# A change to a kernel

A Trainium2 kernel in Tile for eight cores. Each change is traced through the code before it is run; then its result is given, and at the end why.

## The inputs

From the reference program:

~~~python
kernel_name = 'mk_sandwich_d1_jaxref_r4_9863d5'
~~~

The reference program's inputs, by name, type and shape, before any split over the cores:

~~~text
L0_attn_hidden_states: bfloat16 [2, 2048, 1024]
L0_attn_w_qkv: bfloat16 [1536, 1024]
L0_attn_b_qkv: bfloat16 [1536]
L0_attn_w_dense: bfloat16 [1024, 1024]
L0_attn_b_dense: bfloat16 [1024]
L0_ffn_W_base: bfloat16 [1024, 1024]
L0_ffn_b_base: bfloat16 [1024]
L0_ffn_W_router: bfloat16 [8, 1024]
L0_ffn_A: bfloat16 [8, 16, 1024]
L0_ffn_B: bfloat16 [8, 1024, 16]
~~~

## The kernel

This version passes the check below. Parts that the changes do not touch are left out, as marked.

~~~python
import functools
import itertools
import numpy as np
import ml_dtypes
from concourse import mybir
import concourse.bass as bass
from concourse.masks import make_identity
ACT = mybir.ActivationFunctionType
ALU = mybir.AluOpType
F32 = mybir.dt.float32
BF = mybir.dt.bfloat16
# ... lines 12 to 18 stand in the diff
        "L0_attn_hidden_states": ("core_a", None, None),
        "L0_attn_w_qkv": (None, ALL8),
        "L0_attn_w_dense": (None, ("core_a", "core_b")),
        "L0_ffn_W_base": (None, ALL8),
        "L0_ffn_W_router": (None, ALL8),
# ... lines 24 to 49 left out
def kernel(tc, ins, outs):
# ... lines 51 to 70 left out
    with (
        tc.tile_pool(name="const", bufs=1) as cst,
        tc.tile_pool(name="wts", bufs=1) as wts,
        tc.tile_pool(name="work", bufs=2) as wk,
        tc.tile_pool(name="pp", bufs=4) as ppool,
        tc.tile_pool(name="small", bufs=3) as sm,
        tc.tile_pool(name="psS", bufs=2, space=bass.MemoryType.PSUM) as psS,
        tc.tile_pool(name="psV", bufs=2, space=bass.MemoryType.PSUM) as psV,
        tc.tile_pool(name="psO", bufs=1, space=bass.MemoryType.PSUM) as psO,
    ):
        WKV = wts.tile([128, 8, 512], BF, name="WKV")
# ... lines 82 to 88 left out
        with tc.collective(replica_groups=G, shared_outs=shared, sems=22) as cc:
            sems = list(cc.sems)
            def bcast(dst, src, pattern, acq):
                s = sems.pop(0)
                inc = cc.remote_dma_broadcast_einops(dst, src, remote_sem=s, repeat=pattern)
                cc.wait_inc(s, inc, acquire=[acq])
            warm_in = cst.tile([1, 8], F32, name="warm_in")
            ctab = cst.tile([128, 320], BF, name="ctab")
            ident, perm, cmask = ctab[:, 0:128], ctab[:, 128:256], ctab[:, 256:320]
# ... lines 98 to 136 left out
                nc.gpsimd.memset(iota8[:, e : e + 1], float(e))
            nc.gpsimd.memset(KGv[:, :, 0, :], 0.0)
            def banks(*tags):
                turn = itertools.cycle(tags)
                def get(dt_, n):
                    tag = next(turn)
                    t_ = (psV if tag == "acc" else psO).tile([128, 512], F32, tag=tag, name="p_" + tag)
                    return t_[:].bitcast(dt_)[:, :n] if dt_ != F32 else t_[:, :n]
                return get
            bank_a, bank_b, bank_all = banks("oA"), banks("oB"), banks("oA", "oB", "acc", "acc")
            def stage(n):
                return wk.tile([128, 1288], BF, tag="stage", name="stage", bufs=3)[:, :n]
            order = tc.manual_schedule()
            order.__enter__()
            def warm(n):
                ps = psS.tile([128, 1024], F32, tag="S", name="warm")
                for _ in range(n):
                    nc.tensor.matmul(ps[:, 0:320], lhsT=ident, rhs=ctab[:], start=True, stop=True)
            ptw = [None, None]
            for e in (1, 0):
                ptw[e] = psS.tile([128, 1024], F32, tag="S", name="ptw")[:].bitcast(BF)[:, 0:1024]
                for n in range(8):
                    nc.tensor.transpose(ptw[e][:, n * 96 : n * 96 + 96], w_nat[:, 2 * n + e, :], ident[0:96, 0:96])
# ... lines 160 to 163 left out
            bcast(WKV[:], mkv, "R p c -> S p R c", WKV[:])
            mq = stage(1024)
            mqv = mq.rearrange("p (h b k d) -> p h b k d", h=2, b=4, k=4)
            for h in range(2):
# ... lines 168 to 171 left out
                bcast(wq, mq[:, h * 512 : h * 512 + 512], "R p c -> S p R c", wq)
# ... lines 173 to 184 left out
            pt = bank_a(BF, 1024)
# ... lines 186 to 199 left out
            def stats():
                return sm.tile([128, 2, 6], F32, tag="st", name="st")
            def moments(st):
                mv = sm.tile([128, 2], F32, tag="mv", name="mv")
                nc.vector.bn_aggr(out=mv[:], in_=st[:].rearrange("p a b -> p (a b)"))
                return mv[:, 0:1], rstd_of(mv)
# ... lines 206 to 223 left out
            class Rope:
                def __init__(self, dst3, ps, bias_cols, nblk, t, act):
                    self.dst3, self.ps, self.nblk, self.t = dst3, ps, nblk, t
                    self.qb = wk.tile([128, 512], BF, tag="qb", name="qb")[:, : 128 * nblk]
                    if act:
                        for b in range(nblk):
                            blk = slice(b * 128, b * 128 + 128)
# ... lines 231 to 233 left out
                    else:
                        nc.vector.tensor_tensor(
                            out=self.blocks(self.qb),
                            in0=self.blocks(ps),
                            in1=bias_cols.unsqueeze(2).broadcast_to([128, nblk, 128]),
                            op=ALU.add,
# ... lines 240 to 242 left out
                def turn(self):
                    nblk = self.nblk
                    nc.tensor.matmul(self.ps, lhsT=perm, rhs=self.qb, start=True, stop=True)
                    t1 = wk.tile([128, 512], BF, tag="t1", name="t1")[:, : 128 * nblk]
                    t2 = wk.tile([128, 512], BF, tag="t2", name="t2")[:, : 128 * nblk]
                    cos = rope[:, self.t, 0].unsqueeze(1).broadcast_to([128, nblk, 128])
                    sin = rope[:, self.t, 1].unsqueeze(1).broadcast_to([128, nblk, 128])
                    nc.vector.tensor_tensor(out=self.blocks(t1), in0=self.blocks(self.qb), in1=cos, op=ALU.mult)
                    nc.vector.tensor_tensor(out=self.blocks(t2), in0=self.blocks(self.ps), in1=sin, op=ALU.mult)
                    four = lambda a: a.rearrange("p (b j q) -> p b j q", b=nblk, j=2)
                    nc.vector.tensor_tensor(out=self.dst3, in0=four(t1), in1=four(t2), op=ALU.add)
            VGf = VG[:, :, :, :].rearrange("r b p f -> (r b) p f")
            src_dv, src_sp = [], []
            for r in range(4):
                for eng, c, b4, dst in ((nc.vector, c_dv, b4_dv, src_dv), (nc.sync, c_sp, b4_sp, src_sp)):
                    if r == 0:
                        dst.append(eng.snap((b4 + c) * 9 + 1))
                    else:
                        dst.append(eng.snap((b4 + (c + r) % 4) * 9 + (c + r) // 4))
            is3 = nc.sync.snap((c_sp + 1) // 4)
            row3 = nc.sync.snap((b4_sp + 3) * 9)
            xnT, Kd, Vd = [], {}, {}
# ... lines 265 to 284 stand in the diff
                for h in range(2):
                    for k in range(8):
                        nc.tensor.matmul(
                            bank[:, h * 128 : h * 128 + 128],
                            lhsT=WKV[:, k, h * 128 : h * 128 + 128],
                            rhs=xT[:, k, :],
# ... lines 291 to 297 stand in the diff
                    turn = Rope(kdst3, bank[:, 0:256], biasT[:, 8:10], 2, t, act)
                vps = ps(F32, 256) if act else bank[:, 256:512]
# ... lines 300 to 308 stand in the diff
                    turn = Rope(kdst3, bank[:, 0:256], biasT[:, 8:10], 2, t, act)
                kdst = KGv[:, :, 1 + 2 * t : 3 + 2 * t, :].rearrange("p r b f -> p r (b f)")
                ksend = lambda: bcast(kdst, kown[:].rearrange("p j h q -> p (j h q)"), "R p f -> S p R f", kdst)
                if act:
                    ksend()
                vown = wk.tile([128, 8, 33], BF, tag="vown", name="vown")
                nc.gpsimd.memset(vown[:, :, 32:33], 1.0)
                vsrc = vps.rearrange("p (k d) -> p k d", k=8)
                if act:
# ... lines 318 to 329 stand in the diff
                vd = wts.tile([128, 2, 2, 264], BF, name="Vd%d" % t)
                for r in range(4):
                    nc.vector.tensor_copy(out=kd[:, :, :, r, :], in_=KG[:, bass.ds(src_dv[r] + 2 * t, 2)])
                    nc.sync.dma_start(
                        out=vd[(r % 2) * 64 : (r % 2) * 64 + 64, :, r // 2, :],
                        in_=VGf[bass.ds(src_sp[r] + 2 * t, 2)].rearrange("b p f -> p b f"),
                    )
                for i in range(2):
                    Kd[2 * t + i] = kd[:, i]
                    Vd[2 * t + i] = vd[:, i]
                if t < 2:
                    nc.vector.tensor_copy(
                        out=KX[:, :, t, :],
                        in_=KG[:, bass.ds((b4_dv + 3) * 9 + 2 + 2 * t, 1)].rearrange("p b h k -> p (b h) k"),
                    )
                todo = (
                    ((VX56[0:64], row3 + is3 * 2), (VX56[64:128], row3 + 2), (VX7[0:64], row3 + 2)),
                    ((VX7[64:128], row3 + is3 * 4),),
                )
                for dst, off in todo[t] if t < 2 else ():
                    nc.sync.dma_start(out=dst, in_=VGf[bass.ds(off, 1)].rearrange("b p f -> (b p) f"))
# ... lines 351 to 353 left out
            def load_tail():
                wd_nat = nat["wd_nat"] = wts.tile([128, 8, 2, 64], BF, name="wd_nat")
                h2_sp = nc.sync.snap(pid_sp % 2)
                wdv = w_dense[:, :].rearrange("(n p) (k h d) -> h p n k d", p=128, k=2, h=2)
                for k in range(2):
                    nc.sync.dma_start(
                        out=wd_nat[:, :, k, :], in_=wdv[bass.ds(h2_sp, 1), :, :, k].rearrange("h p n d -> (h p) n d")
                    )
                wb_nat = nat["wb_nat"] = wts.tile([128, 8, 128], BF, name="wb_nat")
                nc.sync.dma_start(out=wb_nat[:], in_=W_base[:, :].rearrange("(n p) d -> p n d", p=128))
                a_nat = nat["a_nat"] = wts.tile([128, 128], BF, name="a_nat")
                nc.sync.dma_start(out=a_nat[:], in_=A_in[:, :, :].rearrange("e r d -> (e r) d"))
                r_nat = nat["r_nat"] = wts.tile([8, 128], BF, name="r_nat")
                nc.sync.dma_start(out=r_nat[:], in_=W_router[:, :])
                bb_nat = nat["bb_nat"] = wts.tile([128, 8, 16], BF, name="bb_nat")
                nc.sync.dma_start(out=bb_nat[:], in_=B_in[:, :, :].rearrange("e o r -> o e r"))
                nc.sync.dma_start(out=bd_b[:], in_=b_dense[:].rearrange("(o f) -> o f", o=1).broadcast_to([128, 1024]))
                nc.sync.dma_start(out=bb_b[:], in_=b_base[:].rearrange("(o f) -> o f", o=1).broadcast_to([128, 1024]))
            def tail_weights(ps):
                yield ("gap", 4)
                wd_nat, wb_nat, a_nat, r_nat, bb_nat = (nat[k] for k in ("wd_nat", "wb_nat", "a_nat", "r_nat", "bb_nat"))
                md = stage(1024)
                pt = ps(BF, 1024)
                for n in range(8):
                    nc.tensor.transpose(
                        pt[:, n * 128 : n * 128 + 128], wd_nat[:, n].rearrange("p k d -> p (k d)"), ident
                    )
                nc.vector.tensor_copy(out=md, in_=pt)
                yield 0.5
                bcast(WD[:], md, "R p f -> S p R f", WD[:])
                yield ("gap", 1)
                mf = stage(1288)
                pt = ps(BF, 1024)
                for n in range(8):
                    nc.tensor.transpose(pt[:, n * 128 : n * 128 + 128], wb_nat[:, n], ident)
                nc.vector.tensor_copy(out=mf[:, 0:1024], in_=pt)
                yield 0.5
                yield ("gap", 1)
                pt = ps(BF, 1024)
                nc.tensor.transpose(pt[:, 0:128], a_nat[:], ident)
                nc.tensor.transpose(pt[:, 128:136], r_nat[:], ident[0:8, 0:8])
                nc.tensor.transpose(pt[:, 136:264], bb_nat[:].rearrange("p e r -> p (e r)"), ident)
                nc.vector.tensor_copy(out=mf[:, 1024:1288], in_=pt[:, 0:264])
                yield 0.2
                bcast(WF[:], mf, "R p f -> S p R f", WF[:])
# ... lines 399 to 409 stand in the diff
                    c0 = (h * 4 + blk) * 128
                    for k in range(8):
                        nc.tensor.matmul(
                            bank[:, blk * 128 : blk * 128 + 128],
                            lhsT=WQ[:, k, c0 : c0 + 128],
                            rhs=xnT[t][:, k, :],
# ... lines 416 to 427 stand in the diff
            def attention(slots, maxima=None):
                todo = []
                step = 0
                def flush(upto):
                    while todo and todo[0][0] <= upto:
                        todo.pop(0)[1]()
                for j in slots:
                    t, jj = j // 2, j % 2
                    if jj == 0:
                        ctxT[t] = wk.tile([128, 8, 128], BF, tag="ctxT", name="ctxT", bufs=4)
                    yield ("slot", j)
                    mrow = maxima(j) if maxima is not None else None
                    for u in range(2):
                        tiles = [(j, 0), (j, 1)] + [(i, a) for i in range(max(0, j - 3), j) for a in range(2)]
                        if j == 5 or j == 7:
                            tiles.append("x")
                        if j == 6:
                            tiles.append("x6")
                        grp = Group(j, u, len(tiles))
                        diag = None
                        for n, tl in enumerate(tiles):
                            if tl == "x6" and mrow is None:
                                part = (PX[u][64:128], VX56[64:128])
                            else:
                                part = scores(j, u, tl, mrow)
                                step += 1
                            last = n == len(tiles) - 1
                            if n == 0:
                                diag = part
                            else:
                                todo.append((step + 2, functools.partial(grp.weigh, *part)))
                            if last:
                                todo.append((step + 2, functools.partial(grp.weigh, *diag)))
                                todo.append((step + 2, grp.normalise))
                                todo.append((step + 4, grp.transpose))
                            flush(step)
                            yield None
                flush(step + 9)
            def scores(j, u, tl, mrow):
                t, jj = j // 2, j % 2
# ... lines 468 to 473 stand in the diff
                    krows = slice(64, 128)
                last = mrow is None
                for h in range(2):
                    for bk in range(2):
                        r = 2 * u + bk
                        rows = slice(32 * r, 32 * r + 32)
                        o = S[:, bk * 512 + h * 256 : bk * 512 + h * 256 + 256]
                        rhs = q[rows, jj, h].rearrange("p b q -> p (b q)")
                        if tl == "x" and j == 5 or tl == "x6":
                            mine = slice(64, 128) if tl == "x6" else slice(0, 64)
                            nc.tensor.matmul(o[mine], lhsT=KX[rows, h, 0, :], rhs=rhs, start=True, stop=last)
                            if mrow is None:
                                rhs6 = QT[3][rows, 0, h].rearrange("p b q -> p (b q)")
                                nc.tensor.matmul(o[64:128], lhsT=KX[rows, h, 0, :], rhs=rhs6, start=True, stop=True)
                        elif tl == "x":
                            nc.tensor.matmul(
                                o, lhsT=KX[rows, h].rearrange("p n k -> p (n k)"), rhs=rhs, start=True, stop=last
                            )
                        else:
                            i, a = tl
                            lk = Kd[i][rows, h, 2 * a : 2 * a + 2, :].rearrange("p r k -> p (r k)")
                            nc.tensor.matmul(o, lhsT=lk, rhs=rhs, start=True, stop=last)
                        if mrow is not None:
                            for p in range(2):
                                g = bk * 4 + h * 2 + p
                                nc.tensor.matmul(
                                    S[krows, g * 128 : g * 128 + 128],
                                    lhsT=SEL[0][:, g, krows],
                                    rhs=mrow[u][:],
# ... lines 503 to 534 left out
            class Group:
# ... lines 536 to 538 left out
                def weigh(self, P, V):
# ... lines 540 to 542 left out
                    for h in range(2):
                        for bk in range(2):
                            kv = 4 * h + 2 * self.u + bk
                            for p in range(2):
                                c0 = bk * 512 + h * 256 + p * 128
                                nc.tensor.matmul(
                                    self.acc[:, h * 4 + bk * 2 + p, :],
                                    lhsT=P[:, c0 : c0 + 128],
                                    rhs=V[:, kv * 33 : kv * 33 + 33],
# ... lines 552 to 563 left out
                def transpose(self):
                    t, jj = self.j // 2, self.j % 2
                    pt = self.bank[:, 264:392].bitcast(BF)
                    cf = self.cn[:].rearrange("p g d -> p (g d)")
                    for h in range(2):
                        nc.tensor.transpose(pt[:, h * 128 : h * 128 + 128], cf[:, h * 128 : h * 128 + 128], ident)
                    dst = ctxT[t][:].rearrange("p (h u e) t -> p u h e t", h=2, u=2)[:, self.u]
                    nc.vector.tensor_copy(
# ... lines 572 to 578 stand in the diff
                for u in range(2):
                    mneg = sm.tile([128, 8], F32, tag="mneg", name="mneg")
                    for bk in range(2):
                        rows = slice(32 * (2 * u + bk), 32 * (2 * u + bk) + 32)
                        for h in range(2):
                            for p in range(2):
                                g = bk * 4 + h * 2 + p
                                lq = QT[t][rows, jj, h, 2 * p : 2 * p + 2, :].rearrange("p e q -> p (e q)")
                                S = psS.tile([128, 1024], F32, tag="S", name="S")
                                win = list(range(max(0, j - 3), j + 1))
                                for n, i in enumerate(win):
                                    o = S[:, n * 256 : n * 256 + 256]
# ... lines 591 to 593 left out
                                    if i == j:
                                        nc.tensor.matmul(
                                            o[:, 0:64], lhsT=ident, rhs=cmask, start=False, stop=True, skip_group_check=True
                                        )
                                m2 = sm.tile([128, 2], F32, tag="m2", name="m2")
                                nc.vector.tensor_reduce(
                                    out=m2[:, 0:1], in_=S[:, 0 : 256 * len(win)], axis=mybir.AxisListType.X, op=ALU.max
                                )
                                if j >= 5:
                                    n0, vm = {5: (1, VMX[:, 0:64]), 6: (1, VMX[:, 64:128]), 7: (2, VMX[:, 128:256])}[j]
                                    o = bank_a(F32, 64 * n0)
# ... lines 605 to 615 left out
                    pt = bank_b(BF, 128)
# ... lines 617 to 621 left out
            def route(hp):
                lg = sm.tile([128, 136], F32, tag="lg", name="lg", bufs=2)
                nc.vector.tensor_copy(out=lg[:], in_=hp)
                mx = sm.tile([128, 8], F32, tag="mx", name="mx")
                ix = sm.tile([128, 8], mybir.dt.uint32, tag="ix", name="ix")
                nc.vector.max_with_indices(mx[:], ix[:], lg[:, 128:136])
                df = sm.tile([128, 1], F32, tag="df", name="df")
                nc.vector.tensor_tensor(out=df[:], in0=mx[:, 1:2], in1=mx[:, 0:1], op=ALU.subtract)
                ee = sm.tile([128, 1], F32, tag="ee", name="ee")
                nc.gpsimd.tensor_tensor(out=ee[:], in0=euler[:], in1=df[:], op=ALU.pow)
                ixf = sm.tile([128, 2], F32, tag="ixf", name="ixf")
                nc.vector.tensor_copy(out=ixf[:], in_=ix[:, 0:2])
                yield ("gap", 2)
                ep = sm.tile([128, 1], F32, tag="ep", name="ep")
                nc.vector.tensor_scalar(out=ep[:], in0=ee[:], scalar1=1.0, scalar2=0.5, op0=ALU.add, op1=ALU.mult)
                ww = sm.tile([128, 2], F32, tag="ww", name="ww")
                nc.vector.reciprocal(out=ww[:, 0:1], in_=ep[:])
                nc.vector.tensor_tensor(out=ww[:, 1:2], in0=ww[:, 0:1], in1=ee[:], op=ALU.mult)
                g1 = sm.tile([128, 8], F32, tag="g1", name="g1")
                g2 = sm.tile([128, 8], F32, tag="g2", name="g2")
                for g, n in ((g1, 0), (g2, 1)):
                    nc.vector.tensor_scalar(
                        out=g[:], in0=iota8[:], scalar1=ixf[:, n : n + 1], scalar2=ww[:, n : n + 1],
                        op0=ALU.is_equal, op1=ALU.mult,
                    )
                nc.vector.tensor_tensor(out=g1[:], in0=g1[:], in1=g2[:], op=ALU.add)
                hw = sm.tile([128, 128], BF, tag="hw", name="hw", bufs=2)
                nc.vector.tensor_tensor(
                    out=hw[:].rearrange("p (e r) -> p e r", e=8),
                    in0=lg[:, 0:128].rearrange("p (e r) -> p e r", e=8),
                    in1=g1[:].unsqueeze(2).broadcast_to([128, 8, 16]),
                    op=ALU.mult,
                )
                return hw
            def post(t, fin, ps_):
                y = wk.tile([128, 1024], BF, tag="y", name="y")
                st = stats()
                for n in range(2):
                    ps = ps_(F32, 512)
# ... lines 661 to 667 stand in the diff
                mr = moments(st)
                yield ("gap", 2)
                yn = wk.tile([128, 1024], BF, tag="yn", name="yn")
                scaled(yn[:], y[:], mr)
                x1 = wk.tile([128, 1024], BF, tag="x1", name="x1")
                nc.vector.tensor_tensor(out=x1[:], in0=yn[:], in1=xt[:, t, :], op=ALU.add)
                yield ("gap", 1)
                st = stats()
                for n in range(2):
                    nc.vector.bn_stats(out=st[:, n, :], in_=x1[:, half(n)])
                mr = moments(st)
                yield ("gap", 3)
                xn = wk.tile([128, 1024], BF, tag="xn", name="xn")
                scaled(xn[:], x1[:], mr)
                yield ("gap", 2)
                xT = wk.tile([128, 8, 128], BF, tag="x1T", name="x1T")
                transposed(xT[:], xn[:], ps_(BF, 1024))
                yield 0.5
                yield ("gap", 2)
                hp = ps_(F32, 136)
# ... lines 688 to 700 stand in the diff
                    ps = ps_(F32, 512)
# ... lines 702 to 708 stand in the diff
                    yield 0.22
                    yield ("gap", 1)
                mr = moments(st)
                yield ("gap", 2)
                yn = wk.tile([128, 1024], BF, tag="yn", name="yn")
                scaled(yn[:], y2[:], mr)
                fin.append(wk.tile([128, 1024], BF, tag="fin", name="fin"))
                nc.vector.tensor_tensor(out=fin[0][:], in0=yn[:], in1=x1[:], op=ALU.add)
            def post_last(t, fin, between):
                ps_all = banks("acc", "acc")
                def shift_of(mr):
                    b = sm.tile([128, 1], F32, tag="shift", name="shift")
                    nc.vector.tensor_scalar(
                        out=b[:], in0=mr[0], scalar1=mr[1][:], scalar2=-1.0, op0=ALU.mult, op1=ALU.mult
                    )
                    return b
                S = psS.tile([128, 1024], F32, tag="S", name="S")
                st = stats()
                for n in range(2):
                    for k in range(8):
                        nc.tensor.matmul(S[:, half(n)], lhsT=ctxT[t][:, k, :], rhs=WD[:, k, half(n)], start=(k == 0), stop=False)
                    nc.tensor.matmul(S[:, half(n)], lhsT=ones1[:], rhs=bd_b[0:1, half(n)], start=False, stop=True)
                    nc.vector.bn_stats(out=st[:, n, :], in_=S[:, half(n)])
                    yield 1.9
                warm(14)
                mr = moments(st)
                z = wk.tile([128, 1024], BF, tag="y", name="y")
                st = stats()
# ... lines 737 to 742 left out
                mr = moments(st)
                warm(14)
                yield 1.9
                xn = wk.tile([128, 1024], BF, tag="xn", name="xn")
# ... lines 747 to 750 left out
                hp = ps_all(F32, 136)
                for k in range(8):
                    nc.tensor.matmul(hp, lhsT=xT[:, k, :], rhs=WF[:, k, 1024:1160], start=(k == 0), stop=(k == 7))
                S = psS.tile([128, 1024], F32, tag="S", name="S")
# ... lines 755 to 758 left out
                hw = yield from route(hp)
# ... lines 760 to 762 left out
                pt = ps_all(BF, 128)
                nc.tensor.transpose(pt, hw[:], ident)
                hwT = sm.tile([128, 128], BF, tag="hwT", name="hwT", bufs=2)
                nc.vector.tensor_copy(out=hwT[:], in_=pt)
                st = stats()
                for n in range(2):
                    nc.tensor.matmul(
                        S[:, half(n)], lhsT=hwT[:], rhs=WF[:, 4 * n : 4 * n + 4, 1160:1288], start=False, stop=True
                    )
                    nc.vector.bn_stats(out=st[:, n, :], in_=S[:, half(n)])
                mr = moments(st)
                b2 = shift_of(mr)
                yn = wk.tile([128, 1024], BF, tag="yn", name="yn")
                f = wk.tile([128, 1024], BF, tag="fin", name="fin")
                nc.scalar.activation(
                    out=yn[:, half(1)], in_=S[:, half(1)], func=ACT.Identity, scale=mr[1][:], bias=b2[:]
                )
                nc.vector.scalar_tensor_tensor(
                    out=yn[:, half(0)], in0=S[:, half(0)], scalar=mr[1][:], in1=x1[:, half(0)], op0=ALU.mult, op1=ALU.add
                )
                nc.vector.tensor_scalar(out=f[:, half(0)], in0=yn[:, half(0)], scalar1=b2[:], scalar2=None, op0=ALU.add)
                nc.vector.tensor_tensor(out=f[:, half(1)], in0=yn[:, half(1)], in1=x1[:, half(1)], op=ALU.add)
                fin.append(f)
            def store(t):
                for b in range(2):
                    ov = out[b].rearrange("(j c i) f -> j c i f", c=4, i=64)
                    for jj in range(2):
                        nc.sync.dma_start(
# ... lines 791 to 797 stand in the diff
                bcast(OB[t][:, :, :], fin[0][:], "R p f -> S R p f", OB[t][:, :, :])
                store(t)
            def finish_last(t, between):
                fin = []
                yield from post_last(t, fin, between)
                for n in range(2):
                    bcast(OL[n][:, :, :], fin[0][:, half(n)], "R p f -> S R p f", OL[n][:, :, :])
                for n in range(2):
                    for b in range(2):
                        ov = out[b].rearrange("(j c i) f -> j c i f", c=4, i=64)
                        for jj in range(2):
                            (nc.sync if jj else nc.scalar).dma_start(
                                out=ov[2 * t + jj, :, :, half(n)], in_=OL[n][4 * b : 4 * b + 4, jj * 64 : jj * 64 + 64, :]
                            )
            def drain(g):
                for _ in g:
                    pass
            class Thread:
                def __init__(self, *parts):
                    self.parts, self.sleep = list(parts), 0
                def advance(self, keep=0):
                    while len(self.parts) > keep:
                        try:
                            got = next(self.parts[0])
                        except StopIteration:
                            self.parts.pop(0)
                            continue
                        if isinstance(got, tuple):
                            self.sleep = got[1]
# ... lines 827 to 889 stand in the diff
                    th.sleep -= 1
                for th in threads:
                    while credit > 0 and th.sleep <= 0:
                        cost = th.advance()
# ... lines 894 to 899 stand in the diff
                nc.vector.tensor_reduce(out=rr[:, 0:1], in_=recf, axis=mybir.AxisListType.X, op=ALU.min)
                nc.vector.tensor_reduce(out=rr[:, 1:2], in_=recf, axis=mybir.AxisListType.X, op=ALU.max)
                bad = sm.tile([128, 2], BF, tag="bad", name="bad")
                nc.vector.tensor_scalar(
# ... lines 904 to 908 left out
                fps = bank_a(F32, 2)
                nc.tensor.matmul(fps, lhsT=onesb[:], rhs=bad[:], start=True, stop=True)
                fl = sm.tile([128, 16], BF, tag="fl", name="fl")
                nc.gpsimd.memset(fl[:], 0.0)
                nc.vector.tensor_copy(out=fl[:, 0:2], in_=fps)
                bcast(FL[:], fl[:], "R p f -> S p R f", FL[:])
                fsum = sm.tile([128, 1], F32, tag="fsum", name="fsum")
                nc.vector.tensor_reduce(
                    out=fsum[:], in_=FL[:].rearrange("p r f -> p (r f)"), axis=mybir.AxisListType.X, op=ALU.add
                )
                flag = sm.tile([128, 1], mybir.dt.int32, tag="flag", name="flag")
                nc.vector.tensor_copy(out=flag[:], in_=fsum[:])
# ... lines 921 to 927 stand in the diff
                        try:
                            next(th)
                        except StopIteration:
                            tail.remove(th)
                    else:
                        for _ in range(3):
                            th.advance()
                        if not th.parts:
                            tail.remove(th)
# ... lines 937 to 939 left out
            with tc.If(unsafe > 0):
                SEL[0] = stage(1024)[0:16, :].rearrange("p (g m) -> p g m", g=8)
                nc.sync.dma_start(out=SEL[0], in_=sel_dram[:, :, :])
# ... lines 943 to 945 left out
                for i in range(8):
                    pt = bank_a(BF, 256)
                    for a in range(2):
                        nc.tensor.transpose(pt[0:1, a * 128 : a * 128 + 128], Vd[i][:, a, 32:33], ident)
                    nc.vector.tensor_scalar(
                        out=VM[i], in0=pt[0:1, :], scalar1=-1.0, scalar2=1e30, op0=ALU.add, op1=ALU.mult
                    )
                pt = bank_a(BF, 256)
                for n, vx in enumerate((VX56, VX7)):
                    nc.tensor.transpose(pt[0:1, n * 128 : n * 128 + 128], vx[:, 32:33], ident)
                nc.vector.tensor_scalar(
                    out=VMX, in0=pt[0:1, :], scalar1=-1.0, scalar2=1e30, op0=ALU.add, op1=ALU.mult
                )
                again, total = sems.pop(0), 0
                for t in range(4):
                    drain(attention((2 * t, 2 * t + 1), row_maxima))
                    fin = []
                    drain(post(t, fin, bank_a))
                    total += cc.remote_dma_broadcast_einops(
                        OB[t][:, :, :], fin[0][:], remote_sem=again, repeat="R p f -> S R p f"
                    )
                cc.wait_inc(again, total, acquire=[o[:] for o in OB])
                for t in range(4):
                    store(t)
~~~

## The check

Each version is built for the chip and then run in the instruction-level simulator with its race detector on. The run must end, and the outputs must be finite and agree with the reference within bounds. A version can fail by a data race, a semaphore race, a deadlock, NaN or inf, wrong values, a read of memory that it has not written, or a refusal by the build. The simulator fills memory that was never written with NaN and refuses most reads of bytes that still belong to an earlier tile. Tile gives a tile its slot at its first write; tiles of one tag take their slots in the order in which the code first writes them, while other ready work may be reordered; a deadlock over slots is found when the kernel is built.

## Change 1, to the kernel above

~~~diff
--- before.py
+++ after.py
@@ -12,7 +12,8 @@
 ALL8 = ("core_a", "core_b", "hbm")
 EPS = 1e-5
 SM_SCALE = 1.0 / 32.0
-PACE = 0.42
+PACE = 0.55
+WARM = 0.16
 SAFE_LO, SAFE_HI = 1e-25, 1e25
 def input_shard_spec():
     return {
@@ -265,20 +266,23 @@
             KX = wts.tile([128, 2, 2, 64], BF, name="KX")
             VX56 = wts.tile([128, 264], BF, name="VX56")
             VX7 = wts.tile([128, 264], BF, name="VX7")
-            def norm_x(t, ps, act=False):
+            pend = []
+            def settle():
+                while pend:
+                    pend.pop(0)()
+            def norm_stats(t):
                 st = stats()
                 for n in range(2):
                     nc.vector.bn_stats(out=st[:, n, :], in_=xt[:, t, half(n)])
-                mr = moments(st)
-                yield ("gap", 2)
+                return moments(st)
+            def norm_scale(t, mr):
                 xn = wk.tile([128, 1024], BF, tag="xn", name="xn")
                 scaled(xn[:], xt[:, t, :], mr)
-                yield ("gap", 1)
+                return xn
+            def norm_turn(t, xn, ps, act=False):
                 xT = wts.tile([128, 8, 128], BF, name="xnT%d" % t)
                 transposed(xT[:], xn[:], ps(BF, 1024), act)
                 xnT.append(xT)
-                yield 0.5
-                yield ("gap", 1)
             def piece(t, ps, act=False):
                 xT = xnT[t]
                 bank = ps(F32, 512)
@@ -291,7 +295,7 @@
                             start=(k == 0),
                             stop=(k == 7),
                         )
-                    yield 0.44
+                    yield 0.53
                 kown = wk.tile([128, 2, 2, 64], BF, tag="kown", name="kown")
                 kdst3 = kown[:].rearrange("p j h q -> p h j q")
                 if act:
@@ -300,9 +304,9 @@
                 for k in range(8):
                     nc.tensor.matmul(vps, lhsT=xT[:, k, :], rhs=WKV[:, k, 256:512], start=(k == 0), stop=False)
                     if k == 3:
-                        yield 0.44
                         if act:
                             turn.turn()
+                        yield 0.53
                 nc.tensor.matmul(vps, lhsT=ones1[:], rhs=bv[:], start=False, stop=True)
                 yield 0.6
                 if not act:
@@ -318,12 +322,17 @@
                     nc.scalar.copy(out=vown[:, :, 0:32], in_=vsrc)
                 else:
                     nc.vector.tensor_copy(out=vown[:, :, 0:32], in_=vsrc)
-                    yield ("gap", 1)
-                    turn.turn()
-                    ksend()
-                    yield 0.11
                 vdst = VG[:, 1 + 2 * t : 3 + 2 * t, :, :].rearrange("r b p f -> r (b p) f")
-                bcast(vdst, vown[:].rearrange("p k d -> p (k d)"), "R p f -> S R p f", vdst)
+                def rest():
+                    if not act:
+                        turn.turn()
+                        ksend()
+                    bcast(vdst, vown[:].rearrange("p k d -> p (k d)"), "R p f -> S R p f", vdst)
+                    sent.add(t)
+                if act:
+                    rest()
+                else:
+                    pend.append(rest)
                 return kown
             def gather(t):
                 kd = wts.tile([128, 2, 2, 4, 64], BF, name="Kd%d" % t)
@@ -399,11 +408,6 @@
                 yield ("gap", 6)
                 sent.add("weights")
             QT = [wts.tile([128, 2, 2, 4, 64], BF, name="QT%d" % t) for t in range(4)]
-            def project_q(t, ps, act=False):
-                while len(xnT) <= t:
-                    yield ("gap", 1)
-                for h in range(2):
-                    yield from project_half(t, h, ps, act)
             def project_half(t, h, ps, act=False):
                 bank = ps(F32, 512)
                 for blk in range(4):
@@ -416,12 +420,11 @@
                             start=(k == 0),
                             stop=(k == 7),
                         )
-                    yield 0.44
+                    if blk == 1:
+                        settle()
+                    yield 0.53
                 turn = Rope(QT[t][:, :, h].rearrange("p j b q -> p b j q"), bank, biasT[:, 4 * h : 4 * h + 4], 4, t, act)
-                yield ("gap", 1)
-                turn.turn()
-                yield 0.22
-                yield ("gap", 1)
+                pend.append(turn.turn)
             PX = [wts.tile([128, 1024], BF, name="PX%d" % u) for u in range(2)]
             REC = wts.tile([128, 16, 8], F32, name="REC")
             ctxT = {}
@@ -468,6 +471,10 @@
                 q = QT[t]
                 S = psS.tile([128, 1024], F32, tag="S", name="S")
                 krows = slice(0, 128)
+                if mrow is None and spent[0] < WARM:
+                    n = int((WARM - spent[0]) * 1950)
+                    nc.tensor.matmul(S[:, 0:n], lhsT=ident, rhs=WKV[:, 0, 0:n], start=True, stop=True)
+                spent[0] = 0.0
                 if mrow is not None and tl == "x" and j == 5:
                     krows = slice(0, 64)
                 elif tl == "x6":
@@ -572,7 +579,7 @@
                         out=dst[:, :, :, jj * 64 : jj * 64 + 64], in_=pt.rearrange("p (h e q) -> p h e q", h=2, e=2)
                     )
                     done.add((self.j, self.u))
-            done, SEL = set(), [None]
+            done, SEL, spent, sent = set(), [None], [0.0], set()
             def row_maxima(j):
                 t, jj = j // 2, j % 2
                 out_ = []
@@ -661,7 +668,7 @@
                     for k in range(8):
                         nc.tensor.matmul(ps, lhsT=ctxT[t][:, k, :], rhs=WD[:, k, half(n)], start=(k == 0), stop=(k == 7))
                         if k % 2:
-                            yield 0.44
+                            yield 0.53
                     nc.vector.tensor_tensor(out=y[:, half(n)], in0=ps, in1=bd_b[:, half(n)], op=ALU.add)
                     nc.vector.bn_stats(out=st[:, n, :], in_=y[:, half(n)])
                     yield ("gap", 1)
@@ -688,13 +695,8 @@
                 for k in range(8):
                     nc.tensor.matmul(hp, lhsT=xT[:, k, :], rhs=WF[:, k, 1024:1160], start=(k == 0), stop=(k == 7))
                 yield 0.5
-                hw = yield from route(hp)
-                yield ("gap", 2)
-                pt = ps_(BF, 128)
-                nc.tensor.transpose(pt, hw[:], ident)
-                hwT = sm.tile([128, 128], BF, tag="hwT", name="hwT", bufs=2)
-                nc.vector.tensor_copy(out=hwT[:], in_=pt)
-                yield ("gap", 1)
+                gate = route(hp)
+                next(gate)
                 y2 = wk.tile([128, 1024], BF, tag="y", name="y")
                 st = stats()
                 for n in range(2):
@@ -702,7 +704,17 @@
                     for k in range(8):
                         nc.tensor.matmul(ps, lhsT=xT[:, k, :], rhs=WF[:, k, half(n)], start=(k == 0), stop=False)
                         if k % 2:
-                            yield 0.44
+                            yield 0.53
+                        if n == 0 and k == 5:
+                            hw = run(gate)
+                    if n == 0:
+                        yield ("gap", 1)
+                        pt = ps_(BF, 128)
+                        nc.tensor.transpose(pt, hw[:], ident)
+                        hwT = sm.tile([128, 128], BF, tag="hwT", name="hwT", bufs=2)
+                        nc.vector.tensor_copy(out=hwT[:], in_=pt)
+                        ps_(BF, 128)
+                        yield ("gap", 2)
                     nc.tensor.matmul(ps, lhsT=hwT[:], rhs=WF[:, 4 * n : 4 * n + 4, 1160:1288], start=False, stop=True)
                     nc.vector.tensor_tensor(out=y2[:, half(n)], in0=ps, in1=bb_b[:, half(n)], op=ALU.add)
                     nc.vector.bn_stats(out=st[:, n, :], in_=y2[:, half(n)])
@@ -791,7 +803,7 @@
                             out=ov[2 * t + jj], in_=OB[t][4 * b : 4 * b + 4, jj * 64 : jj * 64 + 64, :]
                         )
             def finish(t, ps):
-                while "weights" not in sent or not {(2 * t + jj, u) for jj in range(2) for u in range(2)} <= done:
+                while not {(2 * t + jj, u) for jj in range(2) for u in range(2)} <= done:
                     yield ("gap", 1)
                 fin = []
                 yield from post(t, fin, ps)
@@ -827,63 +839,62 @@
                             return None
                         return got
                     return None
-            def kv(t, ps):
-                yield from norm_x(t, ps)
-                yield from piece(t, ps)
-                sent.add(t)
-            def gathers(ts):
-                for t in ts:
+            def gathers():
+                yield ("gap", 2)
+                gather(1)
+                for t in (2, 3):
                     while t not in sent:
                         yield ("gap", 1)
-                    yield ("gap", 6)
+                    yield ("gap", 7)
                     gather(t)
-                    yield 0.05
-            sent = set()
+                    yield 0.01
             def run(g):
                 while True:
                     try:
                         next(g)
                     except StopIteration as stop:
                         return stop.value
+            def early(ps):
+                for t in (2, 3):
+                    mr = norm_stats(t)
+                    yield from project_half(t - 1, 0, ps)
+                    xn = norm_scale(t, mr)
+                    yield from project_half(t - 1, 1, ps)
+                    yield ("gap", 1)
+                    norm_turn(t, xn, ps)
+                    settle()
+                    yield 0.75
+                    yield ("gap", 2)
+                    yield from piece(t, ps)
+                    if t == 2:
+                        continue
+                for h in range(2):
+                    yield from project_half(3, h, ps)
+                yield ("gap", 1)
+                settle()
+                yield ("gap", 1)
+                yield from tail_weights(ps)
             warm(8)
-            run(norm_x(0, bank_all, True))
-            n1 = norm_x(1, bank_all, True)
-            next(n1)
+            norm_turn(0, norm_scale(0, norm_stats(0)), bank_all, True)
             kown0 = run(piece(0, bank_all, True))
-            run(n1)
-            run(piece(1, bank_all, True))
             behind(kown0[0:1, 0, 0, 0:1], xt[0:1, 2, 0:1], xt[64:65, 2, 0:1], rope[0:1, 2, 0, 0:1])
             load_x(2, 4)
             load_rope(2, 4)
-            warm(6)
-            h0, h1 = (project_half(0, h, bank_all, True) for h in range(2))
-            for _ in range(5):
-                next(h0)
-            for _ in range(4):
-                next(h1)
-            run(h0)
-            run(h1)
             gather(0)
-            def first_gather():
-                load_tail()
-                yield ("gap", 2)
-                gather(1)
-                yield 0.05
-            thread_a = Thread(project_q(1, bank_a), project_q(2, bank_a), project_q(3, bank_a), finish(1, bank_a))
-            thread_b = Thread(
-                kv(2, bank_b), kv(3, bank_b), tail_weights(bank_b), finish(0, bank_b), finish(2, bank_b)
-            )
-            thread_c = Thread(first_gather(), gathers((2,)), gathers((3,)))
-            threads = (thread_a, thread_b, thread_c)
-            left = {2: ((thread_a, 3), (thread_c, 2)), 4: ((thread_b, 4), (thread_a, 2), (thread_c, 1)), 5: ((thread_b, 3), (thread_a, 1)), 6: ((thread_c, 0),)}
-            credit, forced = 0.0, []
+            run(project_half(0, 0, bank_all, True))
+            run(project_half(0, 1, bank_all, True))
+            mr1 = norm_stats(1)
+            settle()
+            norm_turn(1, norm_scale(1, mr1), bank_all, True)
+            run(piece(1, bank_all, True))
+            load_tail()
+            bank_ab = banks("oA", "oB")
+            thread_a = Thread(early(bank_ab), finish(0, bank_ab), finish(1, bank_ab), finish(2, bank_ab))
+            thread_c = Thread(gathers())
+            threads = (thread_a, thread_c)
+            credit = 0.0
             for got in attention(range(8)):
                 if got is not None:
-                    for th, n in left.get(got[1], ()):
-                        while len(th.parts) > n:
-                            forced.append((got[1], threads.index(th)))
-                            th.sleep = 0
-                            th.advance(n)
                     continue
                 credit = min(credit + PACE, 1.0)
                 for th in threads:
@@ -894,6 +905,7 @@
                         if cost is None:
                             break
                         credit -= cost
+                        spent[0] += cost
             def check_range():
                 rr = sm.tile([128, 2], F32, tag="rr", name="rr")
                 recf = REC[:].rearrange("p n g -> p (n g)")
@@ -921,7 +933,7 @@
                 flags.append(flag)
             flags = []
             last = finish_last(3, check_range)
-            tail = [last, thread_a, thread_b]
+            tail = [last, thread_a]
             while tail:
                 for th in list(tail):
                     if th is last:
~~~

### Trace

1. The hunks, in order.
 - Constants: `PACE = 0.55` and a new `WARM = 0.16`.
 - `norm_x` is split into `norm_stats`, `norm_scale` and `norm_turn`. A `pend` list and `settle()` are added.
 - `piece`: the K turn and both sends move into `rest()`, which is deferred when `act` is false (banks, tags kown, vown, qb).
 - `project_q` is removed. `project_half` defers `turn.turn` and settles at `blk == 1`.
 - `scores`: a filler matmul into `S[:, 0:n]`, tag S.
 - `done, SEL, spent, sent` are defined together.
 - `post`: costs change, `gate = route(hp)` is driven in two parts, and the `pt` transpose moves inside the n == 0 trip, with one extra `ps_(BF, 128)`.
 - `finish` drops the "weights" condition.
 - Driver: `early`, `gathers`, a new prologue order, `bank_ab`, two threads, no forced advances, and `spent[0] += cost`. The tail list shrinks.

2. Constants and names. `spent` and `sent` are created before `run(piece(0, ...))` and before attention runs. `nat` is filled by `load_tail()` before `tail_weights` starts inside `early`. All names are bound in time.

3. Prologue with `bank_all` (oA, oB, acc, acc). Does a deferred turn lose its bank?
 - `norm_turn(0)` takes oA; piece 0 takes oB and acc.
 - Half (0,0) takes acc and its turn is pended. Half (0,1) takes oA and settles the first turn at blk 1, then pends its own on oA.
 - `settle()` runs before `norm_turn(1)`, which takes oB. Piece 1 takes acc and acc, and with `act` true its `rest()` is immediate.
 - Every turn is issued before its bank is asked for again. Closed by the two `settle()` calls.

4. `early(bank_ab)`, alternating oA and oB.
 - t = 2: half (1,0) oA; half (1,1) oB, settling (1,0) at blk 1; `norm_turn(2)` oA; `settle()` frees oB; piece 2 oB, with `rest` pended.
 - t = 3: half (2,0) oA, settling piece 2 at blk 1; half (2,1) oB; `norm_turn(3)` oA; settle; piece 3 oB.
 - Last: half (3,0) oA settles piece 3; half (3,1) oB; settle; `tail_weights` oA, oB, oA.
 - At most one turn is pending when the next `Rope` is built, so qb with two slots suffices. kown and vown also have two slots. No bank is claimed while a pended turn still needs it.

5. Forced advances are gone. Are QT and Kd written before the slots that read them? Steps per slot are 4, 8, 12, 16, 16, 18, 18, 18, so slot 2 starts after step 12, slot 4 after 40, slot 6 after 74.
 - Step 1: credit 0.55, two yields of 0.53, credit -0.51. Steps 2 to 7 give one yield each. At step 8 credit is 0.16, thread_a returns gap 1 and thread_c takes gap 2.
 - Step 9: `norm_turn(2)`, then `settle()`, so QT[1] is complete. Step 10: thread_c calls `gather(1)`. Both precede step 12.
 - Piece 2 runs from step 12; `sent.add(2)` falls at step 16; QT[2] is complete at step 23. thread_c sees credit at step 22 and sleeps 7. It is awake at 29 but next finds positive credit at step 36, when `gather(2)` runs, before step 40.
 - QT[3] settles at step 37 and `gather(3)` runs at 43, before slot 5's x tile and slot 6. The margins are thin but every slot finds its tiles.

6. Filler matmul. With `spent[0]` zero, n = int(0.16 * 1950) = 312, which fits one 512-column bank, and `WKV[:, 0, 0:n]` has 512 columns, written by the broadcast whose wait acquires WKV. The following matmuls into `S[:, 0:256]` have `start=True`. The Trainium skill's PSUM page says a first matmul clears the bits of its region and overwrites, and MATMULs complete in program order on TensorE. The 128-row filler shares the array rows of the 32-row score matmul after it. No stale sum remains.

7. `post` on the thread path, with `bank_ab`. Requests: y halves oA, oB; transpose oA; hp oB; then n == 0 `ps` oA; `pt` oB; the extra request turns to oA without any write, so it takes no slot; n == 1 `ps` oB. hp was copied out by `next(gate)` (`tensor_copy(out=lg[:], in_=hp)`), so `pt` gets its slot. `run(gate)` returns hw before `pt` uses it. n == 1 takes oB after hwT has been copied. The eight requests keep the parity for the next `post`. This path closes.

8. `post` has a second caller: under `tc.If(unsafe > 0)` stands `drain(post(t, fin, bank_a))`, unchanged by the diff. `bank_a` is `banks("oA")`, one tag, in `psO` with `bufs=1`: a single slot. Is `ps` still live when `pt` asks for it?
 - n == 0: `ps = ps_(F32, 512)` is oA, first written by the k = 0 matmul; k = 0 to 7 all have `stop=False`.
 - Then `pt = ps_(BF, 128)` is a new oA tile. Its first write is `nc.tensor.transpose(pt, hw[:], ident)`, which needs the slot of `ps` released.
 - `ps` still has accessors: `nc.tensor.matmul(ps, lhsT=hwT[:], ..., stop=True)` and the `tensor_tensor` into y2. That matmul reads hwT, which is copied from `pt`.
 - So the transpose into `pt` waits for the release of `ps`, the release waits for the hwT matmul, and that waits for `pt`. Tiles of one tag take their slots in the order in which the code first writes them, `ps` before `pt`, so no reordering opens it.
 - Before the change `pt` was requested and copied to hwT before `ps`, so one slot was enough.

9. Is that cycle conditional on the run-time flag? The block inside `tc.If` is traced and given slots when the kernel is built, whatever `unsafe` later holds. Slots are settled at the build, so the cycle appears there, with t = 0 the first trip.

10. Remaining places. `finish` without "weights": `tail_weights` is the end of `early`, earlier in the same thread, so WD and WF are broadcast first. The tail with `last` on acc and S and thread_a on oA and oB shares no bank. The printed bcasts each still pop one semaphore, as before.

11. Weighing: the timing simulation of step 5 and the pended turns of steps 3 and 4 come out whole, and the filler is legal. The single-slot `bank_a` caller of `post` meets a circular wait between `ps` and `pt` on every schedule. The build should be expected to report a slot deadlock.

Verdict before the run: it deadlocks (chance of passing: 4 in 100).

### Result

The version deadlocked.

~~~text
concourse.bass_interp.DeadlockException: Deadlock detected!
Tile p_oA_4119 (needed by I-4120, InstMatmult from kernel.py::713) is waiting for a slot of tag 'oA' of pool 'psO' (bufs=1); all of that tag's slots are held by p_oA_4098.
Tile m2_6062 (needed by I-6063, InstTensorReduce from kernel.py::606) is waiting for a slot of tag 'm2' (without tag= or offset=, a tile's tag is its name) of pool 'small' (bufs=3); all of that tag's slots are held by m2_6008, m2_6026, m2_6044.
Tile S_6088 (needed by I-6089, InstMatmult from kernel.py::599) is waiting for a slot of tag 'S' (without tag= or offset=, a tile's tag is its name) of pool 'psS' (bufs=2); all of that tag's slots are held by S_6052, S_6070.
If the tiles on a line above must be live at the same time, raise bufs= for their tag or give some of them another tag.
Core 0, ins I-4122, InstTensorCopy from kernel.py::715 deadlocked waiting for instruction I-4120, InstMatmult from kernel.py::713 to complete in instruction I-4122
Core 0, ins I-4124, InstMatmult from kernel.py::718 deadlocked waiting for instruction I-4122, InstTensorCopy from kernel.py::715 to complete in instruction I-4124
Core 0, ins I-4125, InstTensorTensor from kernel.py::719 deadlocked waiting for instruction I-4124, InstMatmult from kernel.py::718 to complete in instruction I-4125
Core 0, ins I-4126, InstBNStats from kernel.py::720 deadlocked waiting for instruction I-4125, InstTensorTensor from kernel.py::719 to complete in instruction I-4126
Core 0, ins I-4128, InstMatmult from kernel.py::705 deadlocked waiting for instruction I-4120, InstMatmult from kernel.py::713 to start in instruction I-4128
Core 0, ins I-4129, InstMatmult from kernel.py::705 deadlocked waiting for instruction I-4120, InstMatmult from kernel.py::713 to start in instruction I-4129
Core 0, ins I-4129, InstMatmult from kernel.py::705 deadlocked waiting for instruction I-4128, InstMatmult from kernel.py::705 to start in instruction I-4129
[cut]
~~~

## Trying a fix

Step 8 found it: p_oA_4119 is `pt`, p_oA_4098 the n == 0 `ps`; I-4120, I-4122 and I-4124 are transpose, `hwT` copy and closing matmul. Lines for m2_6062 and S_6088 point into unchanged `row_maxima`, likely stuck behind them; the message is cut. `post` needs two alternating banks there.

~~~diff
--- before.py
+++ after.py
@@ -973,5 +973,5 @@
                     drain(attention((2 * t, 2 * t + 1), row_maxima))
                     fin = []
-                    drain(post(t, fin, bank_a))
+                    drain(post(t, fin, bank_ab))
                     total += cc.remote_dma_broadcast_einops(
                         OB[t][:, :, :], fin[0][:], remote_sem=again, repeat="R p f -> S R p f"
~~~

With `bank_ab`, `ps` and `pt` always take different tags, whichever comes first, and the extra request sends the second `ps` to the bank that the `hwT` copy frees. The eight requests keep the turn. No tile or semaphore is added, and `row_maxima` frees its oA and oB tiles before `post` needs them. The risk is a race or a wrong value in the new order or the filler that the build failure hid. Chance of passing: 82 in 100.

The patched version passed the check.

The patched version passed in the simulator and was not run on a chip. The pass confirms that two alternating tags end the build's deadlock, and it bears out the reading of the m2 and S lines as later work stuck behind it. The patch cures the fault and gives up no part of the change. `ps_(BF, 128)` still asks for a tile only to pass a turn. That `row_maxima` frees its oA and oB tiles rests partly on left-out lines.

## Why change 1 failed

The rule comes from the message: a slot of a tile's tag must be free before its first write. A slot held by a tile whose last matmul needs the new tile's data never comes free if the new tile can take no other slot. The earlier kernel was protected with `bank_a` because it copied `pt` to `hwT` before it asked for `ps`.

On a chip. The build stops while the instructions are being ordered, so no program exists and nothing reaches a chip.

The trace in hindsight. The verdict before the run was right, and steps 8 and 9 decided it. Step 7 is false in its tags: "y halves oA, oB; transpose oA; hp oB; then n == 0 `ps` oA; `pt` oB". `early` makes 4 + 4 + 2 + 3 = 13 requests, and step 4 itself ends on oA. The first `post` therefore starts on oB: y oB, oA, transpose oB, hp oA, `ps` oB, `pt` oA, extra oB, n == 1 oA. The tags still differ, so its conclusion stands. The printed part of the message lists no wait for the extra, unwritten tile, which fits step 7's view that it takes no slot. The margins of step 5 are consistent with the patched version, which keeps that schedule. Step 10 is false where it says that the tail "shares no bank": `check_range`, which is passed to `last`, asks for `fps = bank_a(F32, 2)`, and thread_a uses tag oA too. The printed part names no wait for that tile, and the patched version keeps the request.

To carry over. When a change moves a tile request between another tile's first matmul and its last, check every caller that supplies the bank function, including one inside an `If`, for whether its tags give two free slots there.
